# A change to a kernel

A Trainium2 kernel in raw Bass. Each change is traced through the code before it is run; then its result is given, and at the end why.

## The inputs

From the reference program:

~~~python
kernel_name = 'mk_seq_postln_d1_jaxref_r8_41af75'
~~~

The reference program's inputs, by name, type and shape:

~~~text
L0_attn_hidden_states: float32 [8, 512, 128]
L0_attn_W_in: float32 [512, 128]
L0_attn_conv_w: float32 [256, 4]
L0_attn_conv_b: float32 [256]
L0_attn_log_dt: float32 [256]
L0_attn_log_A_real: float32 [256, 8]
L0_attn_A_imag: float32 [256, 8]
L0_attn_C_re: float32 [256, 8]
L0_attn_C_im: float32 [256, 8]
L0_attn_D: float32 [256]
L0_attn_W_out: float32 [128, 256]
L0_ffn_gate_w: float32 [8, 128]
L0_ffn_gate_b: float32 [8]
L0_ffn_expert_bias: float32 [8]
L0_ffn_w1: float32 [8, 128, 512]
L0_ffn_b1: float32 [8, 512]
L0_ffn_w2: float32 [8, 512, 128]
L0_ffn_b2: float32 [8, 128]
~~~

## The kernel

This version passes the check below. Parts that the changes do not touch are left out, as marked.

~~~python
import math
from contextlib import ExitStack
import numpy as np
import concourse.bass as bass
from concourse import mybir
F32 = mybir.dt.float32
I32 = mybir.dt.int32
U32 = mybir.dt.uint32
ALU = mybir.AluOpType
ACT = mybir.ActivationFunctionType
AX = mybir.AxisListType
P = 128
BATCH, SEQ, DM = 8, 512, 128
CHAN, STATES, TAPS = 256, 8, 4
EXPERTS, DFF = 8, 512
TOKENS = BATCH * SEQ
CHUNK = P
CHUNKS = SEQ // CHUNK
TILES = TOKENS // P
PAIRS = TILES // 2
GH = 8
GROUPS = CHAN // GH
LAGS = CHUNKS - 1
SCOLS = LAGS * BATCH
# ... lines 25 to 33 stand in the diff
TWO_PI = 6.2831850
QUARTER = float(math.pi / 2)
TURN = float(1.0 / (2.0 * math.pi))
T_SLOTS = 8
X_BANKS, Z_BANKS = (0, 1, 4, 5), (2, 3, 6, 7)
A_BATCH = 2
def wait_past(engine, semaphore, count):
    if not isinstance(count, int) or count > 0:
        engine.wait_ge(semaphore, count)
def wait_apart(engine, semaphore, count):
    if not isinstance(count, int) or count > 0:
        engine.wait_ge(semaphore, count)
        engine.nop(nofuse=True)
def build(nc, hidden, hidden_t, hidden_r, w_in_t, conv_w, conv_b, states, d_skip, w_out_t, gate_w_t,
          gate_b, expert_bias, w1, b1, w2, b2, out):
# ... lines 49 to 55 stand in the diff
    with ctx:
        def sb(name, shape, dt=F32):
            return ctx.enter_context(nc.sbuf_tensor(name, shape, dt))
        def sem(name):
            return ctx.enter_context(nc.semaphore(name))
        bank = [ctx.enter_context(nc.psum_tensor(f"bank{i}", [P, 512], F32)) for i in range(8)]
        X = sb("X", [P, CHAN, TILES])
        Z = sb("Z", [P, TILES, CHAN])
        BR = sb("BR", [P, 3 * 4096])
        CR = sb("CR", [P, GROUPS * KLEN])
        TR = sb("TR", [P, T_SLOTS * GH * CHUNK])
        RW = sb("RW", [P, 4096])
        EN = sb("EN", [P, 3840])
        Btab = BR[:, :].rearrange("p (m r n g) -> p m r n g", m=3, r=2, g=GROUPS)
        Ctab = CR[:, :].rearrange("p (g j) -> p g j", g=GROUPS)
        turnsC = BR[:, 0:GROUPS * KLEN].rearrange("p (g j) -> p g j", g=GROUPS)
# ... lines 72 to 78 stand in the diff
        XT = sb("XT", [P, A_BATCH, SEQ])
        XR = EN[:, 2688:2688 + A_BATCH * (SEQ + TAPS - 1)].rearrange("p (k c) -> p k c", k=A_BATCH)
        Win = sb("Win", [P, 2 * CHAN])
        Wx = sb("Wx", [P, TAPS, CHAN])
        cbias = sb("cbias", [P, CHAN])
        BC = Wx[:, :, :].rearrange("p t c -> p (t c)").rearrange("p (k m c) -> p k m c", k=2, m=4)
# ... lines 85 to 92 left out
        epscol = sb("epscol", [P, 1])
# ... lines 94 to 97 left out
        ident = sb("ident", [P, P])
        LATE = 2048 + 384
        before = CR[:, LATE:LATE + P]
        ones = CR[:, LATE + P:LATE + 2 * P]
# ... lines 102 to 138 stand in the diff
        B1 = BR[:, 8192:12288].rearrange("p (e f) -> p e f", e=EXPERTS)
        B2 = CR[:, 0:1024].rearrange("p (e d) -> p e d", e=EXPERTS)
        XS = CR[:, 1024:1024 + 3 * ROW].rearrange("p (s c) -> p s c", s=3)
        O = CR[:, 2048:2048 + 384].rearrange("p (s c) -> p s c", s=3)
        Hs = EN[:, 0:1536].rearrange("p (s c) -> p s c", s=3)
        HT = EN[:, 1536:3072].rearrange("p (s c) -> p s c", s=3)
# ... lines 145 to 158 left out
        s_wo = sem("output_weights_loaded")
        s_wx = sem("conv_weights_ready")
        s_const = sem("constants_ready")
        s_pstep = sem("pool_step")
# ... lines 163 to 192 left out
        s_zs = sem("gates_ready")
# ... lines 194 to 202 left out
        s_s = sem("states_summed")
        s_v = sem("states_ready")
# ... lines 205 to 210 stand in the diff
        s_hr = [sem(f"residual_loaded{k}") for k in range(4)]
        s_r = sem("residual_added")
        s_st = sem("stats_ready")
# ... lines 214 to 219 stand in the diff
        s_lp = sem("logits_summed")
        s_lg = sem("logits_ready")
# ... lines 222 to 237 stand in the diff
        s_xs = [sem(f"slots_loaded{k}") for k in range(3)]
        s_ep = sem("slots_transposed")
# ... lines 240 to 256 left out
        def block_of(r, k, behind):
            n = r * 3 + (k - behind)
# ... lines 259 to 264 stand in the diff
            sp.dma_start(prm[:, :, :], states).then_inc(s_params, 16)
            sp.dma_start(Wx[:, :, :].rearrange("p t c -> p (t c)"), conv_w.rearrange("t c -> (t c)").unsqueeze(0).to_broadcast([P, TAPS * CHAN]))\
              .then_inc(s_cw, 16)
            sp.dma_start(cbias[:, :], conv_b.to_broadcast([P, CHAN])).then_inc(s_cw, 16)
# ... lines 269 to 271 left out
            sp.dma_start(gbias[:, 1, :], expert_bias.to_broadcast([P, EXPERTS])).then_inc(s_late, 16)
            sp.wait_ge(s_dec, 2)
            sp.dma_start(rows_dram[0, :].rearrange("(n g) -> n g", g=GROUPS), sm[0:64, AR, :]).then_inc(s_rows, 16)
            sp.dma_start(rows_dram[1, :].rearrange("(n g) -> n g", g=GROUPS), sm[0:64, TURNS, :]).then_inc(s_rows, 16)
# ... lines 276 to 288 stand in the diff
                    sp.wait_ge(s_tm, group - (T_SLOTS - 1))
                sp.dma_start(Tring[:, k, :, :], toeplitz[:, bass.ds(group * GH, GH), :]).then_inc(s_t[k], 16)
# ... lines 291 to 295 left out
            def load_residual(r, k):
                if not isinstance(r, int):
                    sp.wait_ge(s_r, r)
                row = (r * CHUNKS + k) * P
# ... lines 300 to 305 left out
            sp.dma_start(W1, w1.rearrange("e d f -> d e f")).then_inc(s_ew, 16)
            sp.dma_start(W2.rearrange("p e (c d) -> p e c d", c=FCH),
                         w2.rearrange("e (c p) d -> p e c d", p=P)).then_inc(s_ew, 16)
            sp.dma_start(B1, b1.rearrange("e f -> (e f)").unsqueeze(0).to_broadcast([P, EXPERTS * DFF]))\
# ... lines 310 to 324 stand in the diff
                for k in range(3):
                    load_slots(r, k)
            for k in range(3):
# ... lines 328 to 347 stand in the diff
            nc.gpsimd.tensor_tensor(Ctab, sm[:, AR, :].unsqueeze(2).to_broadcast([P, GROUPS, KLEN]),
                                    jrow[:, :].unsqueeze(1).to_broadcast([P, GROUPS, KLEN]), ALU.mult)\
              .then_inc(s_cexpo, 1)
            nc.gpsimd.tensor_tensor(turnsC, sm[:, TURNS, :].unsqueeze(2).to_broadcast([P, GROUPS, KLEN]),
                                    jrow[:, :].unsqueeze(1).to_broadcast([P, GROUPS, KLEN]), ALU.mult).then_inc(s_cg, 1)
            nc.gpsimd.memset(Kx[:, :, :], 0.0).then_inc(s_const, 1)
# ... lines 354 to 360 stand in the diff
                pool.wait_ge(s_bs, i * 2)
                for half in range(2):
                    pool.wait_ge(s_be, i * 2 + (half - 1))
                    for q in parts:
                        part = Btab[:, bass.ds(i - 1, 1), q, half * 32:half * 32 + 32, :].rearrange("p m n g -> p (m n g)")
                        last = nc.gpsimd.tensor_tensor(part, part, decay[:, half, :], ALU.mult)
# ... lines 367 to 379 left out
            for k in range(2):
                group_tables(0, k)
# ... lines 382 to 420 stand in the diff
                at = block_of(r, k, 0)
                if at:
                    n, slot, turn = at
                    e = pool.value_load(bexp[0:1, bass.ds(n, 1)], min_val=0, max_val=EXPERTS - 1)
                    pool.wait_ge(s_xs[slot], (turn + 1) * 16)
                    wait_past(pool, s_f1, n - 2)
# ... lines 427 to 433 stand in the diff
                if at:
                    n, slot, turn = at
                    if not isinstance(turn, int) or turn > 0:
                        pool.wait_ge(s_out[slot], turn * 16)
                    wait_apart(pool, s_xb2, n + 1)
                    nc.gpsimd.tensor_copy(tok[:, 3 + slot:4 + slot], tok[:, slot:slot + 1]).then_inc(s_tk, 1)
            def store(r, k):
                at = block_of(r, k, 4)
                if at:
                    n, slot, turn = at
# ... lines 444 to 447 left out
            def step(r, k):
                pass_tokens(r, k)
                residual_and_bias(r, k)
                store(r, k)
# ... lines 452 to 461 left out
        def _(act):
# ... lines 463 to 508 left out
            act.wait_ge(s_ct, 1)
            nc.scalar.activation(BR[:, 0:GROUPS * KLEN], BR[:, 0:GROUPS * KLEN], ACT.Sin, scale=TWO_PI).then_inc(s_cs, 1)
# ... lines 511 to 517 stand in the diff
            keep_batch(2, 1)
            state_table(3)
# ... lines 520 to 526 left out
            def group_input(r, k):
                g = r * 2 + k
                wait_past(act, s_tm, g - 1)
                nc.scalar.activation(XG[:, k, :, :], X[:, bass.ds(g * GH, GH), :], ACT.Copy).then_inc(s_xg, 1)
            def group_product(r, k):
                g = r * 2 + k
                wait_past(act, s_y, g - 1)
# ... lines 534 to 540 stand in the diff
            for k in range(2):
                group_input(0, k)
            for r in range(1, GROUPS // T_SLOTS):
# ... lines 544 to 555 left out
            with act.Fori(1, GROUPS // 2 - 1) as r:
                groups_and_gate(r)
# ... lines 558 to 582 stand in the diff
                    n, slot, turn = at
                    act.wait_ge(s_ep, n + 1)
                    wait_past(act, s_up, n - 2)
                    nc.scalar.activation(XsT[:, slot, :], bank[6][:, 0:P], ACT.Copy).then_inc(s_ext, 1)
            def expert_deviation(r, k):
                at = block_of(r, k, 4)
                if at:
                    n, slot, turn = at
# ... lines 591 to 600 left out
            def step(r, k):
                copy_slots(r, k)
                expert_deviation(r, k)
                relu(r, k)
# ... lines 605 to 614 left out
        def _(dve):
            steps = [0]
            def done(instruction):
                steps[0] += 1
                instruction.then_inc(s_vstep, 1)
                dve.wait_ge(s_vstep, steps[0])
# ... lines 621 to 710 left out
            done(ts(v(T1), v(PP), 0.0, None, ALU.is_lt))
# ... lines 712 to 718 stand in the diff
            dve.wait_ge(s_sel0, 1)
            for j in range(2):
                at = bass.AP(TR[:, :].tensor, j * 16 * P, [[T_SLOTS * GH * CHUNK, P], [P + GH, 16], [1, GH]])
                last = tt(at, v(AMP)[:, j * 16:j * 16 + 16].unsqueeze(2).to_broadcast([P, 16, GH]),
# ... lines 723 to 736 left out
            state_turns(1, 0)
# ... lines 738 to 744 stand in the diff
                nc.vector.tensor_copy(Kx[:, j, CHUNK - 1:KROW - 1], bank[4 + j][:, 0:CHUNK]).then_inc(s_kx, 1)
            dve.wait_ge(s_kx, 2)
            tt(Kx[:, :, CHUNK - 1], Kx[:, :, CHUNK - 1], dskip[:, :], ALU.add).then_inc(s_kx, 1)
# ... lines 748 to 778 left out
            with dve.Fori(1, GROUPS // 2) as r:
                states(r, 0)
                output(r - 1, 1)
# ... lines 782 to 858 stand in the diff
            dve.wait_ge(s_be2, 1)
            def bias_hidden(r, k):
                at = block_of(r, k, 1)
                if at:
                    n, slot, turn = at
# ... lines 864 to 868 left out
            def normalize(r, k):
                at = block_of(r, k, 4)
                if at:
                    n, slot, turn = at
                    dve.wait_ge(s_f5, n + 1)
                    nc.vector.reciprocal(ers[:, slot:slot + 1], esd[:, slot:slot + 1]).then_inc(s_f6, 1)
                    dve.wait_ge(s_f6, n + 1)
                    ts(F[:, slot, :], F[:, slot, :], emv[:, slot, 0:1], ers[:, slot:slot + 1], ALU.subtract, ALU.mult)\
                      .then_inc(s_f7, 1)
# ... lines 878 to 890 left out
            def step(r, k):
                bias_hidden(r, k)
                normalize(r, k)
                residual(r, k)
# ... lines 895 to 904 left out
        def _(pe):
# ... lines 906 to 940 left out
            def mix(r, k):
# ... lines 942 to 955 left out
                for h in range(GH):
                    at, part = h // 4 * P, h % 4 * TILES
                    last = mm(yt[part:part + TILES, at:at + P], xg[:, h, :], Tring[:, k, h, :], start=True, stop=True)
                last.then_inc(s_tm, 1)
            def finish(r, k):
# ... lines 961 to 968 left out
                mm(y[:, GH * TILES:GH * (TILES + SCOLS)], BC[:, slot, LAGS, :],
# ... lines 970 to 976 stand in the diff
                finish(0, k - 1)
            with pe.Fori(1, GROUPS // T_SLOTS) as r:
                for k in range(T_SLOTS):
# ... lines 980 to 1024 stand in the diff
                at = block_of(r, k, 0)
                if at:
                    n, slot, turn = at
# ... lines 1028 to 1030 left out
            def up(r, k):
                at = block_of(r, k, 1)
                if at:
                    n, slot, turn = at
# ... lines 1035 to 1061 left out
            def step(r, k):
                transpose_slots(r, k)
                up(r, k)
                transpose_hidden(r, k)
                down(r, k)
# ... lines 1067 to 1114 left out
        args.append(nc.dram_tensor(name, x.shape, _mybir.dt.from_np(x.dtype), kind="ExternalInput").ap())
# ... lines 1116 to 1119 left out
~~~

## The check

Each version is built for the chip and then run in the instruction-level simulator with its race detector on. The run must end, and the outputs must be finite and agree with the reference within bounds. A version can fail by a data race, a semaphore race, a deadlock, NaN or inf, wrong values, a read of memory that it has not written, or a refusal by the build. The simulator fills memory that was never written with NaN and refuses most reads of bytes that still belong to an earlier tile. The race detector takes semaphore waits and drains, with what follows from them, as order. Queue order serves between TensorE's matmuls and transposes, except in the row-tile case below; on another engine it does not order a compute instruction's write after an earlier compute instruction's read, whatever the distance. It also counts as data races, when nothing orders them, two engines on one PSUM bank and 32-partition quadrant, reads included; two matmuls from different row tiles of one tiling mode into one bank and quadrant; and two Pool instructions in which different Q7 cores both read or both write the same 16 partitions, the cores being counted from each operand's start partition. A wait on an engine's compute instruction covers its earlier compute instructions. Most reads of SBUF or PSUM bytes last written under another tensor's name are refused, padding included.

## Change 1, to the kernel above

~~~diff
--- before.py
+++ after.py
@@ -25,9 +25,11 @@
 KLEN = CHUNK + 1
 KROW = 2 * CHUNK
 BLOCKS = TILES + EXPERTS - 1
+REGION = TOKENS + P
+QUADS = TILES // 4
 ROW = DM + 4
 TOKEN_COL = DM
-NO_TOKEN = 1 << 17
+NO_TOKEN = float(1 << 17)
 FCH = DFF // P
 EPS = 1e-5
 MAGIC = float(1.5 * 2 ** 23)
@@ -49,7 +51,8 @@
     kext = nc.dram_tensor("kernel_rows", [CHAN, KROW], F32).ap()
     rows_dram = nc.dram_tensor("decay_and_turns", [2, GH * STATES * GROUPS], F32).ap()
     toeplitz = bass.AP(kext.tensor, 0, [[1, P], [KROW, CHAN], [1, CHUNK]])
-    slots_dram = nc.dram_tensor("dispatched_rows", [BLOCKS * P, ROW], F32).ap()
+    spare = BLOCKS - TILES
+    slots_dram = nc.dram_tensor("dispatched_rows", [EXPERTS * REGION + spare * P, ROW], F32).ap()
     out_rows = out.rearrange("b l d -> (b l) d")
     hidden_rows = hidden.rearrange("b l d -> (b l) d")
     ctx = ExitStack()
@@ -72,7 +75,6 @@
         wholeC = BR[:, GROUPS * KLEN:2 * GROUPS * KLEN].rearrange("p (g j) -> p g j", g=GROUPS)
         Tring = TR[:, :].rearrange("p (s h u) -> p s h u", s=T_SLOTS, h=GH)
         Sel = TR[:, 0:4096].rearrange("p (g c) -> p g c", g=GROUPS)
-        X1 = TR[:, 0:TILES * ROW].rearrange("p (j c) -> p j c", j=TILES)
         decay_row = RW[:, 0:2048]
         turns_row = RW[:, 2048:4096]
         decay = EN[:, 0:2048].rearrange("p (s c) -> p s c", s=2)
@@ -102,37 +104,43 @@
         WoT = CR[:, LATE + 256:LATE + 512].rearrange("p (j d) -> p j d", j=2)
         gwT = sb("gwT", [P, EXPERTS])
         gbias = sb("gbias", [P, 2, EXPERTS])
-        empty_row = TR[:, 4096 + 2 * KROW:4096 + 2 * KROW + ROW]
         XG = RW[:, 0:512].rearrange("p (k h t) -> p k h t", k=2, h=GH)
         YT = RW[:, 512:1024].rearrange("p (k c) -> p k c", k=2)
         G = RW[:, 0:1024].rearrange("p (k c) -> p k c", k=4)
         GT = RW[:, 1024:2048].rearrange("p (k c) -> p k c", k=4)
         HR = RW[:, 2048:2560].rearrange("p (k c) -> p k c", k=4)
-        R = RW[:, 2560:3072].rearrange("p (k c) -> p k c", k=4)
-        X1T = RW[:, 3072:3584].rearrange("p (k c) -> p k c", k=4)
-        N4 = RW[:, 3584:4096].rearrange("p (k c) -> p k c", k=4)
+        X1T = RW[:, 2560:3072].rearrange("p (k c) -> p k c", k=4)
+        R = RW[:, 3072:4096].rearrange("p (s k c) -> p s k c", s=2, k=4)
+        X1 = TR[:, 0:8 * ROW].rearrange("p (s k c) -> p s k c", s=2, k=4)
+        empty_row = TR[:, 8 * ROW:9 * ROW]
         st = sb("st", [P, 4, 6])
         mv = sb("mv", [P, 4, 2])
         sd = sb("sd", [P, 4])
-        rs = sb("rs", [P, 4])
+        rs = sb("rs", [P, 2, 2, 4])
         LG = sb("LG", [P, 4, EXPERTS])
         top = sb("top", [P, 4, 8])
         IDX = CR[:, LATE + 512:LATE + 544].bitcast(U32).rearrange("p (j c) -> p j c", c=8)
         def late(at, shape, dt=F32):
             view = CR[:, LATE + 768 + at:LATE + 768 + at + shape]
             return view if dt == F32 else view.bitcast(dt)
-        idxf = late(0, TILES)
-        posf = late(32, TILES)
-        pos = late(64, TILES, U32)
+        tokf = late(0, TILES)
+        pos = late(32, 8, U32).rearrange("p (s k) -> p s k", s=2)
+        idxf = late(40, 4)
+        posf = late(44, 4)
+        tail = late(48, EXPERTS, I32)
+        ebase = late(56, EXPERTS)
+        free_row = late(64, EXPERTS)
+        total = late(72, EXPERTS)
         brow = late(96, BLOCKS + 1)
         bexpf = late(136, BLOCKS + 1)
         bexp = late(176, BLOCKS + 1, I32)
         tok = late(216, 6, U32)
-        cnt = late(256, 6 * EXPERTS).rearrange("p (i e) -> p i e", e=EXPERTS)
-        erow = late(304, EXPERTS)
-        OH = EN[:, 0:256].rearrange("p (e j) -> p e j", e=EXPERTS)
-        run = EN[:, 256:512].rearrange("p (e j) -> p e j", e=EXPERTS)
-        rt = EN[:, 512:768].rearrange("p (e j) -> p e j", e=EXPERTS)
+        cnt = late(224, 4 * EXPERTS).rearrange("p (i e) -> p i e", e=EXPERTS)
+        erow = late(256, EXPERTS)
+        bstart = late(264, BLOCKS + 1)
+        first_row = late(304, BLOCKS + 1, I32)
+        OH = EN[:, 0:32].rearrange("p (k e) -> p k e", e=EXPERTS)
+        place = EN[:, 32:64].rearrange("p (k e) -> p k e", e=EXPERTS)
         bcmp = EN[:, 768:768 + (BLOCKS + 1) * EXPERTS].rearrange("p (b e) -> p b e", e=EXPERTS)
         W1 = BR[:, 0:4096].rearrange("p (e f) -> p e f", e=EXPERTS)
         W2 = BR[:, 4096:8192].rearrange("p (e q) -> p e q", e=EXPERTS)
@@ -205,6 +213,7 @@
         s_y = sem("group_done")
         s_yc = sem("mixer_output_copied")
         s_g = sem("gated_ready")
+        s_g2 = sem("gated_by_pool_ready")
         s_tp = sem("gated_transposed")
         s_gt = sem("gated_t_copied")
         s_o = sem("mixer_projected")
@@ -214,6 +223,7 @@
         s_mv = sem("moments_ready")
         s_sd = sem("deviation_ready")
         s_rs = sem("scale_ready")
+        s_rc = sem("reciprocal_ready")
         s_x1 = sem("x1_ready")
         s_xp = sem("x1_transposed")
         s_x1t = sem("x1_t_copied")
@@ -222,16 +232,17 @@
         s_top = sem("maxima_ready")
         s_ix = sem("indices_ready")
         s_idx = sem("choices_ready")
-        s_empty = sem("slots_emptied")
+        s_empty = sem("spare_blocks_emptied")
+        s_tail = sem("tail_rows_ready")
+        s_tails = sem("tails_emptied")
+        s_pl = sem("places_step")
         s_oh = sem("one_hot_ready")
         s_cp = sem("counts_ready")
         s_pos = sem("positions_ready")
         s_be2 = sem("block_experts_ready")
-        s_sc = sem("rows_dispatched")
+        s_sc = [sem(f"rows_dispatched{k}") for k in range(2)]
         s_rconst = sem("routing_constants_ready")
         s_tk = sem("token_numbers_passed")
-        s_tok = sem("token_numbers_ready")
-        s_x1c = sem("x1_kept")
         s_xb2 = sem("residual_biased")
         s_rstep = sem("routing_step")
         s_ew = sem("expert_weights_loaded")
@@ -259,6 +270,11 @@
             if isinstance(n, int) and not 0 <= n < BLOCKS:
                 return None
             return n, (k - behind) % 3, r + (k - behind) // 3
+        def quad_of(r, k, behind):
+            n = r * 2 + (k - behind)
+            if isinstance(n, int) and not 0 <= n < QUADS:
+                return None
+            return n, (k - behind) % 2, r + (k - behind) // 2
         block = ctx.enter_context(nc.Block())
         @block.sync
         def _(sp):
@@ -276,13 +292,9 @@
             sp.wait_ge(s_rows, 32)
             sp.dma_start(decay_row, rows_dram[0:1, :].to_broadcast([P, 2048])).then_inc(s_rowl, 16)
             sp.dma_start(turns_row, rows_dram[1:2, :].to_broadcast([P, 2048])).then_inc(s_rowl, 16)
-            sp.wait_ge(s_const, 1)
-            for n in range(BLOCKS):
-                sp.dma_start(slots_dram[n * P:(n + 1) * P, :], empty_row[:, :]).then_inc(s_empty, 16)
             sp.wait_ge(s_kx, 3)
             sp.dma_start(kext.rearrange("(j p) c -> p j c", p=P), Kx[:, :, :]).then_inc(s_kd, 16)
             sp.wait_ge(s_kd, 16)
-            sp.wait_ge(s_empty, 16 * BLOCKS)
             def load_toeplitz(r, k):
                 group = r * T_SLOTS + k
                 if not isinstance(r, int):
@@ -310,15 +322,27 @@
               .then_inc(s_ew, 16)
             sp.dma_start(B2, b2.rearrange("e d -> (e d)").unsqueeze(0).to_broadcast([P, EXPERTS * DM]))\
               .then_inc(s_ew, 16)
-            with sp.Fori(1, TILES // 4) as r:
+            sp.wait_ge(s_rconst, 1)
+            sp.dma_start(slots_dram[EXPERTS * REGION:, :].rearrange("(n p) c -> p n c", p=P),
+                         empty_row.unsqueeze(1).to_broadcast([P, spare, ROW])).then_inc(s_empty, 16)
+            with sp.Fori(1, QUADS) as r:
                 for k in range(4):
                     load_residual(r, k)
+            sp.wait_ge(s_tail, 1)
+            for e in range(EXPERTS):
+                row = sp.value_load(tail[0:1, e:e + 1], min_val=0, max_val=EXPERTS * REGION - P)
+                sp.dma_start(slots_dram[bass.ds(row, P), :], empty_row).then_inc(s_tails, 16)
             def load_slots(r, k):
                 n = r * 3 + k
                 wait_past(sp, s_ep, n - 2)
                 wait_past(sp, s_xb2, n - 2)
-                sp.dma_start(XS[:, k, :], slots_dram[bass.ds(n * P, P), :]).then_inc(s_xs[k], 16)
-            sp.wait_ge(s_sc, 16 * TILES)
+                row = sp.value_load(first_row[0:1, bass.ds(n, 1)], min_val=0, max_val=EXPERTS * REGION + (spare - 1) * P)
+                sp.dma_start(XS[:, k, :], slots_dram[bass.ds(row, P), :]).then_inc(s_xs[k], 16)
+            sp.wait_ge(s_be2, 1)
+            sp.wait_ge(s_empty, 16)
+            sp.wait_ge(s_tails, 16 * EXPERTS)
+            for k in range(2):
+                sp.wait_ge(s_sc[k], 8 * TILES)
             for k in range(3):
                 load_slots(0, k)
             with sp.Fori(1, BLOCKS // 3) as r:
@@ -328,20 +352,17 @@
                 sp.wait_ge(s_out[k], 16 * (BLOCKS // 3))
         @block.gpsimd
         def _(pool):
-            nc.gpsimd.memset(empty_row[:, :], 0.0).then_inc(s_pstep, 1)
-            pool.wait_ge(s_pstep, 1)
-            nc.gpsimd.memset(empty_row[:, TOKEN_COL:TOKEN_COL + 1].bitcast(I32), NO_TOKEN).then_inc(s_const, 1)
             nc.gpsimd.memset(XR[:, :, SEQ:], 0.0).then_inc(s_pad, 1)
             nc.gpsimd.iota(jrow[:, :], [[1, KLEN]], base=0, channel_multiplier=0, allow_small_or_imprecise_dtypes=True)
             nc.gpsimd.iota(tau[:, :], [[CHUNK, LAGS]], base=0, channel_multiplier=1, allow_small_or_imprecise_dtypes=True)
             nc.gpsimd.memset(mask16[:, :], 1.0).then_inc(s_pstep, 1)
-            pool.wait_ge(s_pstep, 2)
+            pool.wait_ge(s_pstep, 1)
             nc.gpsimd.affine_select(out=mask16[:, :], in_=mask16[:, :], compare_op=ALU.is_ge, fill=0.0, base=0,
                                     pattern=[[-GH, 2 * GH]], channel_multiplier=1).then_inc(s_pstep, 1)
-            pool.wait_ge(s_pstep, 3)
+            pool.wait_ge(s_pstep, 2)
             nc.gpsimd.affine_select(out=mask16[:, :], in_=mask16[:, :], compare_op=ALU.is_ge, fill=0.0, base=GH - 1,
                                     pattern=[[GH, 2 * GH]], channel_multiplier=-1).then_inc(s_pstep, 1)
-            pool.wait_ge(s_pstep, 4)
+            pool.wait_ge(s_pstep, 3)
             nc.gpsimd.tensor_tensor(mask8[:, :], mask16[:, 0:GH], mask16[:, GH:2 * GH], ALU.add).then_inc(s_const, 1)
             nc.gpsimd.memset(TR[:, 0:4096], 0.0).then_inc(s_sel0, 1)
             pool.wait_ge(s_dec, 2)
@@ -354,7 +375,7 @@
             nc.gpsimd.memset(ident[:, :], 1.0)
             nc.gpsimd.memset(epscol[:, :], EPS)
             nc.gpsimd.memset(quarter[:, :], QUARTER).then_inc(s_pstep, 1)
-            pool.wait_ge(s_pstep, 5)
+            pool.wait_ge(s_pstep, 4)
             nc.gpsimd.affine_select(out=ident[:, :], in_=ident[:, :], compare_op=ALU.is_equal, fill=0.0, base=0,
                                     pattern=[[-1, P]], channel_multiplier=1).then_inc(s_const, 1)
             def state_product(i, parts):
@@ -382,39 +403,51 @@
             with pool.Fori(1, GROUPS // 2) as r:
                 for k in range(2):
                     group_tables(r, k)
-            def gate(r):
-                wait_past(pool, s_tp, r * 4)
-                for k in range(4):
-                    nc.gpsimd.tensor_tensor(G[:, k, :], X[:, :, bass.ds(r + k * BATCH, 1)].rearrange("p c t -> p (c t)"),
-                                            Z[:, bass.ds(r + k * BATCH, 1), :].rearrange("p t c -> p (t c)"), ALU.mult)\
-                      .then_inc(s_g, 1)
-            def keep_x1(r):
-                wait_apart(pool, s_x1, (r + 1) * 4)
-                nc.gpsimd.tensor_copy(X1[:, bass.ds(r * 4, 4), 0:DM], N4).then_inc(s_x1c, 1)
+            def gate(r, k):
+                at = quad_of(r, k, 0)
+                if at:
+                    n, slot, turn = at
+                    wait_past(pool, s_tp, n * 4)
+                    for k in range(2, 4):
+                        tile = bass.ds(n + k * BATCH, 1)
+                        nc.gpsimd.tensor_tensor(G[:, k, :], X[:, :, tile].rearrange("p c t -> p (c t)"),
+                                                Z[:, tile, :].rearrange("p t c -> p (t c)"), ALU.mult).then_inc(s_g2, 1)
+            def dispatch(r, k):
+                at = quad_of(r, k, 2)
+                if at:
+                    n, slot, turn = at
+                    wait_apart(pool, s_pos, n + 1)
+                    wait_apart(pool, s_x1, n + 1)
+                    for k in range(4):
+                        pool.indirect_dma_start(slots_dram, bass.IndirectOffsetOnAxis(pos[:, slot, k:k + 1], 0),
+                                                X1[:, slot, k, :], None).then_inc(s_sc[slot], 16)
+            def step(r, k):
+                gate(r, k)
+                dispatch(r, k)
             pool.wait_ge(s_yc, GROUPS)
             pool.wait_ge(s_zs, GROUPS // 2)
-            nc.gpsimd.iota(X1[:, :, TOKEN_COL:TOKEN_COL + 1].bitcast(I32), [[P, TILES], [0, 1]], base=0,
-                           channel_multiplier=1)
-            nc.gpsimd.memset(X1[:, :, TOKEN_COL + 1:ROW], 0.0).then_inc(s_tok, 1)
-            gate(0)
+            nc.gpsimd.memset(empty_row, 0.0).then_inc(s_pstep, 1)
+            pool.wait_ge(s_pstep, 5)
+            nc.gpsimd.memset(empty_row[:, TOKEN_COL:TOKEN_COL + 1], NO_TOKEN).then_inc(s_rconst, 1)
+            nc.gpsimd.iota(tokf, [[P, TILES]], base=0, channel_multiplier=1, allow_small_or_imprecise_dtypes=True)
+            nc.gpsimd.memset(X1[:, :, :, TOKEN_COL:], 0.0).then_inc(s_rconst, 1)
             nc.gpsimd.memset(ones, 1.0)
             nc.gpsimd.iota(erow, [[1, EXPERTS]], base=0, channel_multiplier=0, allow_small_or_imprecise_dtypes=True)
+            nc.gpsimd.iota(ebase, [[REGION, EXPERTS]], base=0, channel_multiplier=0, allow_small_or_imprecise_dtypes=True)
+            nc.gpsimd.iota(free_row, [[REGION, EXPERTS]], base=0, channel_multiplier=0, allow_small_or_imprecise_dtypes=True)
             nc.gpsimd.iota(brow, [[1, BLOCKS + 1]], base=0, channel_multiplier=0, allow_small_or_imprecise_dtypes=True)
             nc.gpsimd.memset(before, 1.0).then_inc(s_rconst, 1)
-            pool.wait_ge(s_rconst, 1)
+            pool.wait_ge(s_rconst, 3)
             nc.gpsimd.affine_select(out=before, in_=before, compare_op=ALU.is_gt, fill=0.0, base=0, pattern=[[1, P]],
                                     channel_multiplier=-1).then_inc(s_rconst, 1)
-            with pool.Fori(1, TILES // 4) as r:
-                gate(r)
-                keep_x1(r - 1)
-            keep_x1(TILES // 4 - 1)
-            pool.wait_ge(s_tok, 1)
-            pool.wait_ge(s_x1c, TILES // 4)
-            pool.wait_ge(s_pos, 1)
-            pool.wait_ge(s_empty, 16 * BLOCKS)
-            for j in range(TILES):
-                pool.indirect_dma_start(slots_dram, bass.IndirectOffsetOnAxis(pos[:, j:j + 1], 0), X1[:, j, :], None)\
-                    .then_inc(s_sc, 16)
+            for r in range(2):
+                for k in range(2):
+                    step(r, k)
+            with pool.Fori(2, QUADS // 2) as r:
+                for k in range(2):
+                    step(r, k)
+            for k in range(2):
+                step(QUADS // 2, k)
             pool.wait_ge(s_ew, 64)
             pool.wait_ge(s_be2, 1)
             def residual_and_bias(r, k):
@@ -427,7 +460,7 @@
                     nc.gpsimd.tensor_tensor(O[:, slot, :], XS[:, slot, 0:DM],
                                             B2[:, bass.ds(e, 1), :].rearrange("p e d -> p (e d)"), ALU.add)
                     wait_apart(pool, s_tk, n - 2)
-                    nc.gpsimd.tensor_copy(tok[:, slot:slot + 1], XS[:, slot, TOKEN_COL:TOKEN_COL + 1].bitcast(U32))\
+                    nc.gpsimd.tensor_copy(tok[:, slot:slot + 1], XS[:, slot, TOKEN_COL:TOKEN_COL + 1])\
                       .then_inc(s_xb2, 1)
             def pass_tokens(r, k):
                 at = block_of(r, k, 3)
@@ -511,7 +544,7 @@
             keep_batch(1, 0)
             keep_batch(1, 1)
             act.wait_ge(s_rowl, 32)
-            act.wait_ge(s_const, 4)
+            act.wait_ge(s_const, 3)
             state_table(1)
             keep_batch(2, 0)
             state_table(2)
@@ -534,7 +567,6 @@
                 nc.scalar.activation(BC[:, k, LAGS, :], Ctab[:, bass.ds(g, 1), 1:KLEN].rearrange("p g j -> p (g j)"),
                                      ACT.Copy).then_inc(s_cc, 1)
                 act.wait_ge(s_tm, g + 1)
-                wait_past(act, s_y, g - 1)
                 nc.scalar.activation(YT[:, k, :], bank[k][:, 0:2 * P], ACT.Copy).then_inc(s_yt, 1)
             act.wait_ge(s_x, 1)
             act.wait_ge(s_be, LAGS * 2)
@@ -558,25 +590,54 @@
             for k in range(2):
                 group_product(GROUPS // 2 - 1, k)
             gate_silu(GROUPS // 2 - 1)
-            def copy_gated(r):
+            def copy_gated(r, k):
+                at = quad_of(r, k, 0)
+                if at:
+                    n, slot, turn = at
+                    for j in range(2):
+                        act.wait_ge(s_tp, n * 4 + (j * 2 + 2))
+                        wait_past(act, s_o, n * 4 + (j * 2 - 2))
+                        nc.scalar.activation(GT[:, j * 2:j * 2 + 2, :].rearrange("p k c -> p (k c)"), bank[j][:, :],
+                                             ACT.Copy).then_inc(s_gt, 1)
+            def deviation(r, k):
+                at = quad_of(r, k, 1)
+                if at:
+                    n, slot, turn = at
+                    act.wait_ge(s_mv, n + 1)
+                    nc.scalar.activation(sd[:, :], mv[:, :, 1], ACT.Sqrt, bias=epscol[:, :]).then_inc(s_sd, 1)
+            def normalize(r, k):
+                at = quad_of(r, k, 1)
+                if at:
+                    n, slot, turn = at
+                    act.wait_ge(s_rs, n + 1)
+                    wait_past(act, s_xp, n - 1)
+                    wait_past(act, s_sc[slot], turn * 64)
+                    for k in range(4):
+                        nc.scalar.activation(X1[:, slot, k, 0:DM], R[:, slot, k, :], ACT.Identity,
+                                             scale=rs[:, slot, 0, k:k + 1], bias=rs[:, slot, 1, k:k + 1])
+                    if isinstance(n, int) and n == 0:
+                        act.wait_ge(s_rconst, 2)
+                    nc.scalar.activation(X1[:, slot, :, TOKEN_COL], tokf[:, bass.ds(n * 4, 4)], ACT.Copy).then_inc(s_x1, 1)
+            def copy_x1(r, k):
+                at = quad_of(r, k, 2)
+                if at:
+                    n, slot, turn = at
+                    act.wait_ge(s_xp, n + 1)
+                    nc.scalar.activation(X1T.rearrange("p k c -> p (k c)"), bank[3][:, :], ACT.Copy).then_inc(s_x1t, 1)
+            def step(r, k):
+                copy_x1(r, k)
+                copy_gated(r, k)
+                deviation(r, k)
+                normalize(r, k)
+            act.wait_ge(s_yc, GROUPS)
+            for r in range(2):
                 for k in range(2):
-                    act.wait_ge(s_tp, r * 4 + (k * 2 + 2))
-                    wait_past(act, s_o, r * 4 + (k * 2 - 2))
-                    nc.scalar.activation(GT[:, k * 2:k * 2 + 2, :].rearrange("p k c -> p (k c)"), bank[k][:, :], ACT.Copy)\
-                      .then_inc(s_gt, 1)
-            def deviation(r):
-                act.wait_ge(s_mv, r + 1)
-                nc.scalar.activation(sd[:, :], mv[:, :, 1], ACT.Sqrt, bias=epscol[:, :]).then_inc(s_sd, 1)
-            def copy_x1(r):
-                act.wait_ge(s_xp, r * 4 + 4)
-                nc.scalar.activation(X1T.rearrange("p k c -> p (k c)"), bank[3][:, :], ACT.Copy).then_inc(s_x1t, 1)
-            copy_gated(0)
-            deviation(0)
-            with act.Fori(1, TILES // 4) as r:
-                copy_gated(r)
-                copy_x1(r - 1)
-                deviation(r)
-            copy_x1(TILES // 4 - 1)
+                    step(r, k)
+            with act.Fori(2, QUADS // 2) as r:
+                for k in range(2):
+                    step(r, k)
+            for k in range(2):
+                step(QUADS // 2, k)
             def copy_slots(r, k):
                 at = block_of(r, k, 0)
                 if at:
@@ -712,7 +773,7 @@
             reflect(T1, 0.5)
             done(ts(v(T1), v(QQ), 0.0, None, ALU.is_lt))
             reflect(T1, 0.0)
-            dve.wait_ge(s_const, 2)
+            dve.wait_ge(s_const, 1)
             done(ts(v(PHI), v(PHI), phase[:, :], None, ALU.add))
             dve.wait_ge(s_hyp, 1)
             done(tt(v(AMP), v(T4), v(DEN), ALU.mult))
@@ -738,7 +799,7 @@
             for k in range(1, 4):
                 bias(1, k)
                 state_turns(1, k)
-            dve.wait_ge(s_const, 3)
+            dve.wait_ge(s_const, 2)
             dve.wait_ge(s_late, 64)
             dve.wait_ge(s_kp, 1)
             for j in range(2):
@@ -782,77 +843,116 @@
                 states(r, 1)
                 output(r, 0)
             output(GROUPS // 2 - 1, 1)
-            def norm(r):
-                dve.wait_ge(s_o, r * 4 + 4)
-                for k in range(4):
-                    dve.wait_ge(s_hr[k], (r + 1) * 16)
-                wait_past(dve, s_x1, r * 4)
-                tt(R.rearrange("p k c -> p (k c)"), bank[2][:, :], HR.rearrange("p k c -> p (k c)"), ALU.add).then_inc(s_r, 1)
-                dve.wait_ge(s_r, r + 1)
-                for k in range(4):
-                    last = nc.vector.bn_stats(st[:, k, :], R[:, k, :])
-                last.then_inc(s_st, 1)
-                wait_apart(dve, s_st, r + 1)
-                for k in range(4):
-                    last = nc.vector.bn_aggr(mv[:, k, :], st[:, k, :])
-                last.then_inc(s_mv, 1)
-                dve.wait_ge(s_sd, r + 1)
-                nc.vector.reciprocal(rs[:, :], sd[:, :]).then_inc(s_rs, 1)
-                dve.wait_ge(s_rs, r + 1)
-                wait_past(dve, s_xp, r * 4)
-                wait_past(dve, s_x1c, r)
-                for k in range(4):
-                    ts(N4[:, k, :], R[:, k, :], mv[:, k, 0:1], rs[:, k:k + 1], ALU.subtract, ALU.mult).then_inc(s_x1, 1)
-            def choose(r):
-                dve.wait_ge(s_lp, r + 1)
-                wait_past(dve, s_idx, r)
-                tt(LG[:, :, :], bank[4][:, 0:32].rearrange("p (k e) -> p k e", k=4),
-                   gbias[:, 0, :].unsqueeze(1).to_broadcast([P, 4, EXPERTS]), ALU.add).then_inc(s_lg, 1)
-                dve.wait_ge(s_lg, r * 2 + 1)
-                tt(LG[:, :, :], LG[:, :, :], gbias[:, 1, :].unsqueeze(1).to_broadcast([P, 4, EXPERTS]), ALU.add)\
-                  .then_inc(s_lg, 1)
-                wait_apart(dve, s_lg, r * 2 + 2)
-                for k in range(4):
-                    last = nc.vector.max(top[:, k, :], LG[:, k, :])
-                last.then_inc(s_top, 1)
-                wait_apart(dve, s_top, r + 1)
-                for k in range(4):
-                    last = nc.vector.max_index(IDX[:, k, :], top[:, k, :], LG[:, k, :])
-                last.then_inc(s_ix, 1)
-                dve.wait_ge(s_ix, r + 1)
-                nc.vector.tensor_copy(idxf[:, bass.ds(r * 4, 4)], IDX[:, :, 0]).then_inc(s_idx, 1)
-            norm(0)
-            with dve.Fori(1, TILES // 4) as r:
-                norm(r)
-                choose(r - 1)
-            choose(TILES // 4 - 1)
-            dve.wait_ge(s_idx, TILES // 4)
-            dve.wait_ge(s_rconst, 2)
-            shape = [P, EXPERTS, TILES]
-            tt(OH[:, :, :], idxf[:, :].unsqueeze(1).to_broadcast(shape), erow[:, :].unsqueeze(2).to_broadcast(shape),
-               ALU.is_equal).then_inc(s_oh, 1)
-            dve.wait_ge(s_cp, 1)
-            totals = bank[6][:, 0:256]
-            flat = lambda a: a[:, :, :].rearrange("p e j -> p (e j)")
+            def gate(r, k):
+                at = quad_of(r, k, 0)
+                if at:
+                    n, slot, turn = at
+                    wait_past(dve, s_tp, n * 4)
+                    for k in range(2):
+                        tile = bass.ds(n + k * BATCH, 1)
+                        tt(G[:, k, :], X[:, :, tile].rearrange("p c t -> p (c t)"), Z[:, tile, :].rearrange("p t c -> p (t c)"),
+                           ALU.mult).then_inc(s_g, 1)
+            def norm(r, k):
+                at = quad_of(r, k, 1)
+                if at:
+                    n, slot, turn = at
+                    dve.wait_ge(s_o, n * 4 + 4)
+                    for k in range(4):
+                        dve.wait_ge(s_hr[k], (n + 1) * 16)
+                    wait_past(dve, s_x1, n - 1)
+                    tt(R[:, slot, :, :].rearrange("p k c -> p (k c)"), bank[2][:, :], HR.rearrange("p k c -> p (k c)"),
+                       ALU.add).then_inc(s_r, 1)
+                    dve.wait_ge(s_r, n + 1)
+                    for k in range(4):
+                        last = nc.vector.bn_stats(st[:, k, :], R[:, slot, k, :])
+                    last.then_inc(s_st, 1)
+                    wait_apart(dve, s_st, n + 1)
+                    for k in range(4):
+                        last = nc.vector.bn_aggr(mv[:, k, :], st[:, k, :])
+                    last.then_inc(s_mv, 1)
+            def scale(r, k):
+                at = quad_of(r, k, 1)
+                if at:
+                    n, slot, turn = at
+                    dve.wait_ge(s_sd, n + 1)
+                    nc.vector.reciprocal(rs[:, slot, 0, :], sd[:, :]).then_inc(s_rc, 1)
+                    dve.wait_ge(s_rc, n + 1)
+                    stt(rs[:, slot, 1, :], mv[:, :, 0], -1.0, rs[:, slot, 0, :], ALU.mult, ALU.mult).then_inc(s_rs, 1)
+            def choose(r, k):
+                at = quad_of(r, k, 2)
+                if at:
+                    n, slot, turn = at
+                    dve.wait_ge(s_lp, n + 1)
+                    tt(LG[:, :, :], bank[4][:, 0:32].rearrange("p (k e) -> p k e", k=4),
+                       gbias[:, 0, :].unsqueeze(1).to_broadcast([P, 4, EXPERTS]), ALU.add).then_inc(s_lg, 1)
+                    dve.wait_ge(s_lg, n * 2 + 1)
+                    tt(LG[:, :, :], LG[:, :, :], gbias[:, 1, :].unsqueeze(1).to_broadcast([P, 4, EXPERTS]), ALU.add)\
+                      .then_inc(s_lg, 1)
+                    wait_apart(dve, s_lg, n * 2 + 2)
+                    for k in range(4):
+                        last = nc.vector.max(top[:, k, :], LG[:, k, :])
+                    last.then_inc(s_top, 1)
+                    wait_apart(dve, s_top, n + 1)
+                    for k in range(4):
+                        last = nc.vector.max_index(IDX[:, k, :], top[:, k, :], LG[:, k, :])
+                    last.then_inc(s_ix, 1)
+                    dve.wait_ge(s_ix, n + 1)
+                    nc.vector.tensor_copy(idxf, IDX[:, :, 0]).then_inc(s_idx, 1)
+                    dve.wait_ge(s_idx, n + 1)
+                    tt(OH, idxf.unsqueeze(2).to_broadcast([P, 4, EXPERTS]), erow.unsqueeze(1).to_broadcast([P, 4, EXPERTS]),
+                       ALU.is_equal).then_inc(s_oh, 1)
+            def places(r, k):
+                at = quad_of(r, k, 2)
+                if at:
+                    n, slot, turn = at
+                    dve.wait_ge(s_cp, n + 1)
+                    counted = bank[5][:, 0:32].rearrange("p (k e) -> p k e", k=4)
+                    tt(place, counted, free_row.unsqueeze(1).to_broadcast([P, 4, EXPERTS]), ALU.add).then_inc(s_pl, 1)
+                    nc.vector.tensor_reduce(total, bank[6][:, 0:32].rearrange("p (k e) -> p e k", k=4), AX.X, ALU.add)\
+                      .then_inc(s_pl, 1)
+                    dve.wait_ge(s_pl, n * 5 + 2)
+                    tt(place, place, OH, ALU.mult).then_inc(s_pl, 1)
+                    tt(free_row, free_row, total, ALU.add).then_inc(s_pl, 1)
+                    dve.wait_ge(s_pl, n * 5 + 4)
+                    nc.vector.tensor_reduce(posf, place, AX.X, ALU.add).then_inc(s_pl, 1)
+                    dve.wait_ge(s_pl, n * 5 + 5)
+                    wait_past(dve, s_sc[slot], turn * 64)
+                    nc.vector.tensor_copy(pos[:, slot, :], posf).then_inc(s_pos, 1)
+            def step(r, k):
+                gate(r, k)
+                norm(r, k)
+                choose(r, k)
+                scale(r, k)
+                places(r, k)
+            dve.wait_ge(s_yc, GROUPS)
+            dve.wait_ge(s_zs, GROUPS // 2)
+            for r in range(2):
+                for k in range(2):
+                    if r == 1 and k == 0:
+                        dve.wait_ge(s_rconst, 4)
+                    step(r, k)
+            with dve.Fori(2, QUADS // 2) as r:
+                for k in range(2):
+                    step(r, k)
+            for k in range(2):
+                step(QUADS // 2, k)
+            dve.wait_ge(s_pl, QUADS * 5)
             c = lambda i: cnt[:, i, :]
-            done(nc.vector.tensor_tensor_scan(flat(run), ones[:, 0:1].to_broadcast([P, EXPERTS * TILES]), totals, 0.0,
-                                              ALU.mult, ALU.add))
-            done(tt(flat(rt), flat(run), totals, ALU.subtract))
-            done(tt(c(0), run[:, :, TILES - 1], rt[:, :, 0], ALU.subtract))
+            nc.vector.tensor_copy(tail, free_row).then_inc(s_tail, 1)
+            done(tt(c(0), free_row, ebase, ALU.subtract))
             done(ts(c(1), c(0), 1.0 / P, (P - 1.0) / P - 0.5 + 0.5 / P, ALU.mult, ALU.add))
             done(ts(c(1), c(1), MAGIC, MAGIC, ALU.add, ALU.subtract))
             done(nc.vector.tensor_tensor_scan(c(2), ones[:, 0:1].to_broadcast([P, EXPERTS]), c(1), 0.0, ALU.mult, ALU.add))
-            done(tt(c(3), c(2), c(1), ALU.subtract))
-            done(stt(c(4), c(3), float(P), rt[:, :, 0], ALU.mult, ALU.subtract))
-            done(tt(flat(rt), flat(rt), bank[5][:, 0:256], ALU.add))
-            done(tt(rt[:, :, :], rt[:, :, :], c(4).unsqueeze(2).to_broadcast(shape), ALU.add))
-            done(tt(flat(rt), flat(rt), flat(OH), ALU.mult))
-            done(nc.vector.tensor_reduce(posf[:, :], rt[:, :, :].rearrange("p e j -> p j e"), AX.X, ALU.add))
-            nc.vector.tensor_copy(pos[:, :], posf[:, :]).then_inc(s_pos, 1)
             shape = [P, BLOCKS + 1, EXPERTS]
             done(tt(bcmp[:, :, :], c(2).unsqueeze(1).to_broadcast(shape), brow[:, :].unsqueeze(2).to_broadcast(shape),
                     ALU.is_le))
             done(nc.vector.tensor_reduce(bexpf[:, :], bcmp[:, :, :], AX.X, ALU.add))
+            done(tt(bcmp[:, :, :], bcmp[:, :, :], c(1).unsqueeze(1).to_broadcast(shape), ALU.mult))
+            done(nc.vector.tensor_reduce(bstart[:, :], bcmp[:, :, :], AX.X, ALU.add))
+            done(tt(bstart, brow, bstart, ALU.subtract))
+            done(ts(bstart, bstart, float(P), None, ALU.mult))
+            done(stt(bstart, bexpf, float(REGION), bstart, ALU.mult, ALU.add))
+            done(nc.vector.tensor_copy(first_row, bstart))
             done(ts(bexpf[:, :], bexpf[:, :], EXPERTS - 1.0, None, ALU.min))
             nc.vector.tensor_copy(bexp[:, :], bexpf[:, :]).then_inc(s_be2, 1)
             dve.wait_ge(s_ew, 64)
@@ -970,7 +1070,7 @@
                    V[:, slot, :, :].rearrange("p h c -> p (h c)"), start=True, stop=True).then_inc(s_y, 1)
             pe.wait_ge(s_z, PAIRS)
             pe.wait_ge(s_kx, 2)
-            pe.wait_ge(s_const, 4)
+            pe.wait_ge(s_const, 3)
             mix(0, 0)
             for k in range(1, T_SLOTS):
                 mix(0, k)
@@ -980,45 +1080,75 @@
                     mix(r, k)
                     finish(r, k - 1)
             finish(GROUPS // T_SLOTS - 1, T_SLOTS - 1)
-            pe.wait_ge(s_const, 4)
             pe.wait_ge(s_late, 64)
-            def output_projection(r):
-                for k in range(4):
-                    pe.wait_ge(s_g, r * 4 + (k + 1))
-                    wait_past(pe, s_gt, r * 2 + (k // 2 - 1))
-                    for j in range(2):
-                        at = (k % 2) * 256 + j * P
-                        last = nc.tensor.transpose(bank[k // 2][:, at:at + P], G[:, k, j * P:j * P + P], ident[:, :])
-                    last.then_inc(s_tp, 1)
-                wait_past(pe, s_r, r)
-                if isinstance(r, int):
-                    pe.wait_ge(s_wo, 16)
-                for k in range(4):
-                    pe.wait_ge(s_gt, r * 2 + (k // 2 + 1))
-                    for j in range(2):
-                        last = mm(bank[2][:, k * DM:k * DM + DM], GT[:, k, j * P:j * P + P], WoT[:, j, :],
-                                  start=(j == 0), stop=(j == 1))
-                    last.then_inc(s_o, 1)
-            def logits(r):
-                wait_past(pe, s_x1t, r)
-                for k in range(4):
-                    pe.wait_ge(s_x1, r * 4 + (k + 1))
-                    nc.tensor.transpose(bank[3][:, k * P:k * P + P], N4[:, k, :], ident[:, :]).then_inc(s_xp, 1)
-                pe.wait_ge(s_x1t, r + 1)
-                wait_past(pe, s_lg, r * 2)
-                for k in range(4):
-                    last = mm(bank[4][:, k * EXPERTS:(k + 1) * EXPERTS], X1T[:, k, :], gwT[:, :], start=True, stop=True)
-                last.then_inc(s_lp, 1)
-            output_projection(0)
-            with pe.Fori(1, TILES // 4) as r:
-                output_projection(r)
-                logits(r - 1)
-            logits(TILES // 4 - 1)
-            pe.wait_ge(s_oh, 1)
-            pe.wait_ge(s_rconst, 2)
-            onehot = OH[:, :, :].rearrange("p e j -> p (e j)")
-            mm(bank[5][:, 0:256], before[:, :], onehot, start=True, stop=True)
-            mm(bank[6][:, 0:256], ones[:, :], onehot, start=True, stop=True).then_inc(s_cp, 1)
+            def transpose_gated(r, k):
+                at = quad_of(r, k, 0)
+                if at:
+                    n, slot, turn = at
+                    for k in range(4):
+                        pe.wait_ge(s_g if k < 2 else s_g2, n * 2 + (k % 2 + 1))
+                        wait_past(pe, s_gt, n * 2 + (k // 2 - 1))
+                        for j in range(2):
+                            at = (k % 2) * 256 + j * P
+                            last = nc.tensor.transpose(bank[k // 2][:, at:at + P], G[:, k, j * P:j * P + P], ident[:, :])
+                        last.then_inc(s_tp, 1)
+            def output_projection(r, k):
+                at = quad_of(r, k, 1)
+                if at:
+                    n, slot, turn = at
+                    wait_past(pe, s_r, n)
+                    if isinstance(n, int) and n == 0:
+                        pe.wait_ge(s_wo, 16)
+                    for k in range(4):
+                        pe.wait_ge(s_gt, n * 2 + (k // 2 + 1))
+                        for j in range(2):
+                            last = mm(bank[2][:, k * DM:k * DM + DM], GT[:, k, j * P:j * P + P], WoT[:, j, :],
+                                      start=(j == 0), stop=(j == 1))
+                        last.then_inc(s_o, 1)
+            def transpose_x1(r, k):
+                at = quad_of(r, k, 2)
+                if at:
+                    n, slot, turn = at
+                    pe.wait_ge(s_x1, n + 1)
+                    wait_past(pe, s_x1t, n)
+                    for k in range(4):
+                        last = nc.tensor.transpose(bank[3][:, k * P:k * P + P], X1[:, slot, k, 0:DM], ident[:, :])
+                    last.then_inc(s_xp, 1)
+            def logits(r, k):
+                at = quad_of(r, k, 2)
+                if at:
+                    n, slot, turn = at
+                    pe.wait_ge(s_x1t, n + 1)
+                    wait_past(pe, s_lg, n * 2)
+                    for k in range(4):
+                        last = mm(bank[4][:, k * EXPERTS:(k + 1) * EXPERTS], X1T[:, k, :], gwT[:, :], start=True, stop=True)
+                    last.then_inc(s_lp, 1)
+            def count(r, k):
+                at = quad_of(r, k, 2)
+                if at:
+                    n, slot, turn = at
+                    pe.wait_ge(s_oh, n + 1)
+                    if isinstance(n, int) and n == 0:
+                        pe.wait_ge(s_rconst, 4)
+                    flat = lambda a: a.rearrange("p k e -> p (k e)")
+                    mm(bank[5][:, 0:32], before[:, :], flat(OH), start=True, stop=False)
+                    for m in range(1, 4):
+                        mm(bank[5][:, m * EXPERTS:32], ones[:, :], flat(OH[:, 0:4 - m, :]), start=False, stop=(m == 3))
+                    mm(bank[6][:, 0:32], ones[:, :], flat(OH), start=True, stop=True).then_inc(s_cp, 1)
+            def step(r, k):
+                output_projection(r, k)
+                transpose_x1(r, k)
+                transpose_gated(r, k)
+                logits(r, k)
+                count(r, k)
+            for r in range(2):
+                for k in range(2):
+                    step(r, k)
+            with pe.Fori(2, QUADS // 2) as r:
+                for k in range(2):
+                    step(r, k)
+            for k in range(2):
+                step(QUADS // 2, k)
             pe.wait_ge(s_ew, 64)
             pe.wait_ge(s_be2, 1)
             def transpose_slots(r, k):
~~~

### Trace

1. Hunks in order.
- Constants: REGION = 4224, QUADS = 8, NO_TOKEN becomes a float.
- `slots_dram` grows to 8·4224 + 7·128 = 34688 rows.
- X1 shrinks to two slots in TR, and `empty_row` moves there. R, X1T move in RW. `rs` becomes [P,2,2,4]. The `late` fields in CR and OH/place in EN are re-laid.
- Semaphores: `s_g2`, `s_rc`, `s_tail`, `s_tails`, `s_pl` and two `s_sc` are new; `s_tok`, `s_x1c` go.
- SP: early emptying leaves; spare and tail emptying and block rows via `first_row` arrive.
- Pool: `s_const`/`s_pstep` renumbered; half the gate; scatter per quad.
- Act: one `s_y` wait dropped; normalization added.
- DVE: half the gate, per-quad places, block table.
- PE: five pipelined stages; counts in banks 5 and 6.

2. Renumbering. `s_pstep`: mask16 memset 1, two selects 2 and 3, the memset of `quarter` 4, `empty_row` 5; the waits read 1, 2, 3, 4, 5. `s_const`: mask8 1, Kx 2, ident 3; DVE waits 1 and 2, Act and PE wait 3. `s_rconst`: token column 1, X1 columns 2, `before` memset 3, select 4; waits 1, 2, 3, 4. All increments of each come from Pool. Counts agree.

3. Layout. CR has 32·129 = 4128 columns; `late` starts at 3200. Fields: tokf 0–32, pos 32–40, idxf 40–44, posf 44–48, tail 48–56, ebase 56–64, free_row 64–72, total 72–80, brow 96–136, bexpf 136–176, bexp 176–216, tok 216–222, cnt 224–256, erow 256–264, bstart 264–304, first_row 304–344. None overlap; 3544 < 4128. TR: X1 0–1056, `empty_row` 1056–1188. RW: X1T 2560–3072, R 3072–4096. EN: OH 0–32, place 32–64, bcmp 768–1088. `rs` grows by 48 bytes.

4. Could the new areas still serve the mixer? Pool, Act and DVE each hold `wait_ge(s_yc, GROUPS)` before their first write, so Tring, XG, YT and Ctab have been consumed. PE's first new instruction waits `s_g`, which DVE raises after `s_yc` and `s_zs`. The dropped `wait_past(act, s_y, g - 1)` repeats the one printed at the head of `group_product`. Closed.

5. Index of the pipeline. `quad_of`, head r = 0, 1: behind 0 gives n = 0..3, behind 1 gives none,0,1,2, behind 2 gives none,none,0,1. Loop r = 2, 3: n = 4..7, 3..6, 2..5. Tail r = 4: behind 0 none, behind 1 gives 7, behind 2 gives 6, 7. At k = 0, behind 1: slot (−1)%2 = 1, turn r − 1, and n = 2r − 1 is odd. Each quad runs once per stage. Tile `n + k * BATCH` pairs with residual row (n·4 + k)·128 and tokf column n·4 + k.

6. Does a cycle of waits form at step s? PE `output_projection(s-1)` needs `s_gt` and `s_r` from step s−1. `transpose_x1(s-2)` needs `s_x1` from Act's step s−1. `transpose_gated(s)` needs gates, which stand first in DVE's and Pool's step and need only `s_tp` 4s. Act's `copy_x1(s-2)` needs the transpose just named, and stands before `copy_gated(s)`. PE `logits` then runs; DVE `norm(s-1)` needs the projection, `choose(s-2)` needs `s_lp`, `scale(s-1)` needs `s_sd`, which Act raises after `copy_gated(s)`. PE `count` needs `s_oh` from `choose`; DVE `places` needs `s_cp`. Pool's `dispatch(s-2)` comes last. The order is acyclic; the head and tail drop stages only.

7. G and GT. Act's GT half j waits `s_o` ≥ 4n + 2j − 2: at n = 1, 2 and 4, the counts after the projections that read that half. G waits `s_tp` 4n. Bank 0 is rewritten after `s_gt` ≥ 2n − 1, bank 1 after 2n. PE's gate counts: `s_g` 2n+1, 2n+2; `s_g2` the same for k = 2, 3. Closed.

8. Is `mv` overwritten by `bn_aggr(n+1)` before the `stt` of quad n has read it? Queue order does not serve on DVE. `norm(n+1)` issues its add after that `stt` and then holds `dve.wait_ge(s_r, n + 1)` (with its own n) before `bn_stats`; that covers the `stt`. Act's read of `mv` is behind `s_sd`. The same wait covers `st`. `sd(n+1)` is written after `s_mv`, which covers the reciprocal of n.

9. `rs` and R by slot: `norm` waits `s_x1` ≥ n − 1, so `normalize(n-2)` is done. X1 slot: Act waits `s_xp` ≥ n − 1 and `s_sc[slot]` ≥ 64·turn; n = 4 waits 128, two quads of four DMAs in slot 0. Only full counts are used, and the next DMAs on that semaphore need `s_x1` of that quad. `pos` has the same wait. X1T: Act's `s_xp` ≥ n + 1 covers the earlier logits on PE.

10. `choose`/`places` chain. `s_pl` rises by five per quad: place, total, product, free_row, posf; waits 5n+2, 5n+4, 5n+5 follow. The free_row write comes after its read is covered. idxf is rewritten after `s_cp`, which follows `s_oh`; OH after `s_cp` and `s_pl`. LG, after `s_idx`, is free again.

11. PSUM. Bank 5: one `start=True` over 32 columns, then ones-products into columns 8m..32 with `start=False`. By the Trainium skill's PSUM page those columns' bits are set, so they add. Tile k receives its prefix plus tiles k−1..0. Bank 6 gives totals. DVE reads both before `s_pl` 5n+2, and the next count waits `s_oh`, raised later. One PSUM operand per DVE instruction. Bank 4 is rewritten after `s_lg` 2n; bank 3 after `s_x1t` n; bank 2 after `s_r` n.

12. Token column. Pool clears columns 128–131 of X1 (`s_rconst` 2); Act writes column 128 after that wait at n = 0, and tokf precedes it on Pool. Dispatch waits `s_x1`, so every column is written. Token numbers are now floats and `tok` is copied with conversion to U32; 131072 and 0..4095 are exact.

13. Rows. Expert e occupies 4224e..; tail = 4224e + count, largest 7·4224 + 4096 = 33664 = the bound. 128 empty rows there fill the last partial block, still inside the region. `first_row` = 4224·bexpf + 128·(b − blocks before). With 32 blocks used, b = 38 gives 33792 + 6·128 = 34560, the bound; seven spare blocks suffice. bexpf is used before its `min`. Could the tail writes race with scatters? The rows are disjoint, because positions stay below tail. SP reads blocks after `s_empty` 16, `s_tails` 128 and each `s_sc` at 256 = 4·64.

14. SP order: `s_rconst` 1 needs Pool past `s_yc`; `s_tail` needs DVE past quad 7, whose residuals SP has already issued. `value_load` of `first_row` follows `s_be2`, which covers its copy. SP now loads 14 registers; nothing printed limits that.

15. New operands: Act Identity with [P,1] scale and bias; float copies to I32/U32 in SBUF; strided X read by DVE from SBUF with Z. The spare DMA pairs [128,7,132] on both sides, partitions in dim 0 of SBUF. No illegal operand found.

16. Weighing. No fault follows from the printed lines. The riskiest access is the X1 slot rewritten under scatters, closed by `wait_past(act, s_sc[slot], turn * 64)`; next is `mv`, closed by the `s_r` wait. What remains is the detector's view of run-time DRAM rows and SP's registers. The forecast is a pass.

Verdict before the run: it passes the check (chance of passing: 79 in 100).

### Result

The version passed the check.

## Why change 1 passed

A near version failed with a semaphore race:

~~~text
SemaphoreRace: Pool (I-630) increments semaphore 193:rows_dispatched from 64 to 80 and is not ordered after Activation (I-1343)'s wait for it >= 64, which can be met by Pool (I-611) (incremented it to 16), Pool (I-614) (incremented it to 32), Pool (I-617) (incremented it to 48), Pool (I-620) (incremented it to 64) and also by Pool (I-614) (incremented it to 32), Pool (I-617) (incremented it to 48), Pool (I-620) (incremented it to 64) and this update: on hardware the wait may pass after either.
~~~

From that version to this one (the hunks that bear on the fault; 14 others are left out):

~~~diff
--- before.py
+++ after.py
@@ -241,5 +241,5 @@
         s_pos = sem("positions_ready")
         s_be2 = sem("block_experts_ready")
-        s_sc = sem("rows_dispatched")
+        s_sc = [sem(f"rows_dispatched{k}") for k in range(2)]
         s_rconst = sem("routing_constants_ready")
         s_tk = sem("token_numbers_passed")
@@ -275,5 +275,5 @@
             if isinstance(n, int) and not 0 <= n < QUADS:
                 return None
-            return n, (k - behind) % 2
+            return n, (k - behind) % 2, r + (k - behind) // 2
         block = ctx.enter_context(nc.Block())
         @block.sync
@@ -342,5 +342,6 @@
             sp.wait_ge(s_empty, 16)
             sp.wait_ge(s_tails, 16 * EXPERTS)
-            sp.wait_ge(s_sc, 16 * TILES)
+            for k in range(2):
+                sp.wait_ge(s_sc[k], 8 * TILES)
             for k in range(3):
                 load_slots(0, k)
@@ -415,10 +416,10 @@
                 at = quad_of(r, k, 2)
                 if at:
-                    n, slot = at
+                    n, slot, turn = at
                     wait_apart(pool, s_pos, n + 1)
                     wait_apart(pool, s_x1, n + 1)
                     for k in range(4):
                         pool.indirect_dma_start(slots_dram, bass.IndirectOffsetOnAxis(pos[:, slot, k:k + 1], 0),
-                                                X1[:, slot, k, :], None).then_inc(s_sc, 16)
+                                                X1[:, slot, k, :], None).then_inc(s_sc[slot], 16)
             def step(r, k):
                 gate(r, k)
@@ -608,8 +609,8 @@
                 at = quad_of(r, k, 1)
                 if at:
-                    n, slot = at
+                    n, slot, turn = at
                     act.wait_ge(s_rs, n + 1)
                     wait_past(act, s_xp, n - 1)
-                    wait_past(act, s_sc, (n - 1) * 64)
+                    wait_past(act, s_sc[slot], turn * 64)
                     for k in range(4):
                         nc.scalar.activation(X1[:, slot, k, 0:DM], R[:, slot, k, :], ACT.Identity,
@@ -916,5 +917,5 @@
                     nc.vector.tensor_reduce(posf, place, AX.X, ALU.add).then_inc(s_pl, 1)
                     dve.wait_ge(s_pl, n * 5 + 5)
-                    wait_past(dve, s_sc, (n - 1) * 64)
+                    wait_past(dve, s_sc[slot], turn * 64)
                     nc.vector.tensor_copy(pos[:, slot, :], posf).then_inc(s_pos, 1)
             def step(r, k):
~~~

The easiest break is slot reuse: Act rewrites `X1[:, slot, ...]` for quad n while the scatters of quad n-2 may still be reading it. In this version `wait_past(act, s_sc[slot], turn * 64)` guards it. Quad 2 waits for 64 on slot 0's own semaphore, which only quad 0's four scatters (4·16) can have raised. Quad 2's scatters come after `wait_apart(pool, s_x1, n + 1)`, and Act raises `s_x1` for that quad only behind its wait. `pos` has the same guard, and the scatters also wait on `s_pos`.

The near version had one `s_sc` and `wait_past(act, s_sc, (n - 1) * 64)`. For n = 2 that is the `>= 64` of I-1343. I-611 to I-620 are quad 0's four scatters; I-630, from 64 to 80, is the first of quad 1, and nothing holds it behind Act's quad 2 or behind the completion of those four. So, as the message has it, 64 could be I-614, I-617, I-620 and I-630 without I-611, and the wait does not prove that quad 0's four scatters are done with slot 0.

The deciding rule is the one the message applies: an increment that a `>=` wait does not count, but that could stand in for one it counts, must be ordered after the wait or after the increments that the wait counts, and I-630 was ordered after neither. The Trainium skill's DMA page gives the ground, that DMAs in flight on one semaphore can fill each other's count, and advises one semaphore per in-flight slot. SP's final wait splits to `8 * TILES` = 256 each, 4·64.

On a chip. No chip run of this version is shown, and a pass in the simulator leaves that open.

The trace in hindsight. The forecast was right. Step 9 decided it: 128 at n = 4, two quads of four scatters, and "the next DMAs on that semaphore need `s_x1` of that quad", which is the ordering the near version lacked. Step 6 leaves out the `s_sc` waits, but they ask for scatters that Pool issues in earlier steps, so its order stands. Step 14's "nothing printed limits that" rested on unseen builder behaviour; the pass settles the registers, and also the detector's view of DRAM rows chosen at run time, both left open in step 16. The pass settles these for the check only.

To carry over. When a change turns a one-time DMA completion wait into a rolling wait that frees alternating buffers, check that no later buffer's DMA can stand in for one that the wait counts: here a semaphore per slot, with the next DMA on it ordered behind the waiter; order behind the counted completions would also serve.
